# A change to a kernel

A Trainium2 kernel in raw Bass. Each change is traced through the code before it is run; then its result is given, and at the end why.

## The inputs

From the reference program:

~~~python
kernel_name = 'mk_gnn_resnorm_d2_gnn_r8_6e7853'
~~~

The reference program's inputs, by name, type and shape:

~~~text
x: float32 [6250, 128]
src: int32 [200000]
dst: int32 [200000]
edge_attr_32: float32 [200000, 32]
edge_weight: float32 [200000]
node_vec: float32 [6250]
L0_gnn_time_w: float32 [32]
L0_gnn_time_b: float32 [32]
L0_gnn_Wx: float32 [128, 128]
L0_gnn_bx: float32 [128]
L0_gnn_Wq: float32 [128, 128]
L0_gnn_bq: float32 [128]
L0_gnn_Wk: float32 [128, 128]
L0_gnn_bk: float32 [128]
L0_gnn_Wv: float32 [128, 128]
L0_gnn_bv: float32 [128]
L0_gnn_We: float32 [128, 64]
L0_gnn_W_ac: float32 [128, 128]
L0_gnn_b_ac: float32 [128]
L1_gnn_We1: float32 [256, 128]
L1_gnn_be1: float32 [128]
L1_gnn_We2: float32 [128, 128]
L1_gnn_be2: float32 [128]
L1_gnn_Wn1: float32 [256, 128]
L1_gnn_bn1: float32 [128]
L1_gnn_Wn2: float32 [128, 128]
L1_gnn_bn2: float32 [128]
~~~

## The kernel

This version passes the check below. Parts that the changes do not touch are left out, as marked.

~~~python
from contextlib import ExitStack
from math import pi
import concourse.bass as bass
from concourse import mybir
F32 = mybir.dt.float32
BF16 = mybir.dt.bfloat16
I32 = mybir.dt.int32
ALU = mybir.AluOpType
ACT = mybir.ActivationFunctionType
AX_X = mybir.AxisListType.X
P = 128
D = 128
FE = 32
J = 8
CH = P * J
HALF = CH // 2
W = 80
SLOTS = 7
AHEAD = 3
FROM = 14
G = 512
# ... lines 22 to 27 stand in the diff
EPS = 1.0e-5
GAMMA = 0.1
def gnn_kernel(nc, x, src, dst, edge_attr, edge_weight, node_vec, time_w, time_b, Wx, bx, Wq, bq, Wk, bk,
               Wv, bv, We, W_ac, b_ac, We1, be1, We2, be2, Wn1, bn1, Wn2, bn2, out):
    N = x.shape[0]
    E = src.shape[0]
    NCH = -(-E // CH)
    LAST = E - CH
    DUP = NCH * CH - E
    SKIP = DUP // P
    TURNS = NCH // SLOTS
    GROUPS = TURNS - FROM
# ... lines 40 to 46 left out
    assert NCH % SLOTS == 0 and TURNS > 1 and REST and FULL // GB == NG - 1
    h_table = nc.dram_tensor("h_table", [NP, ROW], F32)
# ... lines 49 to 54 left out
    with ExitStack() as whole:
        def sb(name, shape, dt=F32, ctx=whole):
            return ctx.enter_context(nc.sbuf_tensor(name, shape, dt))
        def sem(name, ctx=whole):
            return ctx.enter_context(nc.semaphore(name))
        def val(eng, v):
            return v if isinstance(v, int) else eng.snap(v)
        def again(eng, s, v):
            if not isinstance(v, int) or v > 0:
                eng.wait_ge(s, v)
        ident = sb("ident", [P, P])
        ones = sb("ones", [P, P])
        iota_row = sb("iota_row", [P, W])
# ... lines 68 to 79 left out
        passed = sem("passed")
# ... lines 81 to 112 left out
        wk = sb("wk", [P, D], ctx=layer0)
        we_bk = sb("we_bk", [P, A2], ctx=layer0)
        bq_c = sb("bq_c", [P, 1], ctx=layer0)
        with ExitStack() as ctx:
# ... lines 117 to 213 left out
            def _(e):
# ... lines 215 to 218 left out
                def turn_x(g, k):
# ... lines 220 to 226 left out
                    for b in range(GB):
                        mm = e.transpose(p_xT[k][:, b * P:(b + 1) * P], rows[:, b, :], ident[:, :])
                    mm.then_inc(xT_full, 1)
                def make_h(g, k):
# ... lines 231 to 237 left out
                    for b in range(GB):
                        mm = e.matmul(p_rows[k][:, b * D:(b + 1) * D], xT[k][:, b * P:(b + 1) * P], wxT[:, :], start=True, stop=True)
# ... lines 240 to 282 left out
            def _(e):
# ... lines 284 to 325 left out
                e.tensor_scalar(span_r[:, BAD + GROUPS - 1:BAD + GROUPS], ends_b[:, GROUPS - 1:GROUPS], -1.0, float(LAST_BLOCK + W - 1),
                                ALU.mult, ALU.add).then_inc(ends_done, 1)
                e.tensor_scalar(block_f[:, :], ends_b[:, :], -float(GB), 0.0, ALU.add, ALU.max).then_inc(ends_done, 1)
                e.wait_ge(ends_done, 13)
                e.tensor_copy(block_i[:, :], block_f[:, :]).then_inc(ends_done, 1)
                e.tensor_reduce(span_m[:, :], span_r[:, :], AX_X, ALU.max).then_inc(ends_done, 1)
# ... lines 332 to 337 left out
        def move_windows(rows_in):
            with ExitStack() as ctx:
# ... lines 340 to 347 left out
                def _(e):
                    e.tensor_scalar(start_b[:, :], start_b[:, :], float(W), float(N), ALU.add, ALU.min).then_inc(moved, 1)
# ... lines 350 to 355 left out
        def pick(e, index):
            return e.value_load(start_i[0:1, bass.ds(index, 1)], min_val=0, max_val=N)
        def shift(c, k):
            return c[0] + (c[1] + k) // SLOTS, (c[1] + k) % SLOTS
        def number(c):
            return c[0] * SLOTS + c[1]
        def is_last(c):
            return isinstance(c[0], int) and number(c) == NCH - 1
        def is_first(c):
            return isinstance(c[0], int) and number(c) == 0
        def gathered_before(c):
            return c[0] * (16 * J)
        def gathered(c):
            return gathered_before(c) + (16 * J - (16 * SKIP if is_last(c) else 0))
        def chunks(e, run, apart_first=None, grouped=None, ahead=0):
            for u in range(SLOTS):
                (apart_first or run)((0, u))
            before = FROM + ahead if grouped else TURNS - 1
# ... lines 374 to 376 left out
            if grouped:
                with e.Fori(0, TURNS - 1 - before) as k:
                    for u in range(SLOTS):
                        grouped((k + before, u), k)
            for u in range(SLOTS):
                if grouped:
                    grouped((TURNS - 1, u), TURNS - 1 - before)
# ... lines 384 to 391 stand in the diff
            feat = [sb(f"feat{k}", [P, J, FE], ctx=ctx) for k in range(SLOTS)]
            qk_win = [sb(f"qk_win{k}", [P, W], ctx=ctx) for k in range(SLOTS)]
            qk_two = [sb(f"qk_two{k}", [P, 2, W], ctx=ctx) for k in range(SLOTS)]
# ... lines 395 to 401 stand in the diff
            other = sb("other", [P, J, W], BF16, ctx=ctx)
            heT1 = sb("heT1", [P, CH], ctx=ctx)
            heT2 = sb("heT2", [P, HALF], ctx=ctx)
            scores_k = [sb(f"score{k}", [P, J, W], ctx=ctx) for k in range(3)]
            top_j = sb("top_j", [P, W], ctx=ctx)
# ... lines 407 to 422 stand in the diff
            loaded = [sem(f"loaded{k}") for k in range(SLOTS)]
# ... lines 424 to 427 left out
            q_done = early_sem("q_done")
            k1_full = early_sem("k1_full")
            k1_done = early_sem("k1_done")
            k2_full = early_sem("k2_full")
# ... lines 432 to 435 left out
            turns_w_done = sem("turns_w_done")
# ... lines 437 to 442 stand in the diff
            turn_full = [sem(f"turn_full{q}") for q in range(3)]
# ... lines 444 to 455 left out
            fade_done = sem("fade_done")
# ... lines 457 to 463 stand in the diff
            fixed = sem("fixed0")
            READY = 3 * SLOTS + 3
            with ExitStack() as c2:
                block = c2.enter_context(nc.Block())
# ... lines 468 to 479 stand in the diff
            def layer0_round(r):
                at_first = isinstance(r, int)
                base = r * TURNS
                with ExitStack() as c2:
                    block = c2.enter_context(nc.Block())
                    def count(c):
                        return (c[0] + base) * SLOTS + c[1]
                    def third(c):
                        return c[1] % 2 if c[1] < SLOTS - 1 else 2
                    def prob_of(c):
# ... lines 490 to 495 stand in the diff
                            at, seen = val(e, g * G), val(e, g + 1)
                            e.wait_ge(k1_done, seen)
                            e.wait_ge(k2_done, seen)
                            e.sem_inc(passed, 1)
                            e.dma_start(qk_table[:, :, bass.ds(at, G)], qk[k][:, :, :]).then_inc(qk_out[k], 16)
                        def load_window(c):
                            u = c[1]
                            start = pick(e, number(c))
                            e.dma_start(qk_win[u][:, :], qk_table[:, 0, bass.ds(start, W)]).then_inc(win_in[u], 16)
                            for k in range(2):
                                e.dma_start(qk_two[u][k:P:2, k, :], qk_table[0:2 * FE, 1, bass.ds(start, W)]).then_inc(win_in[u], 16)
                            e.dma_start(top_d[u][W:W + 1, :, :], qk_table[2 * FE:A2, 1, bass.ds(start, W)].unsqueeze(1).broadcast_to([1, 2, W])).then_inc(win_in[u], 16)
                        def load_src(c):
                            u = c[1]
                            at = LAST if is_last(c) else val(e, number(c) * CH)
                            by_p = "(j p) -> p j" if is_last(c) else "(p j) -> p j"
                            again(e, rows_in[u], val(e, gathered_before(c)))
                            e.sem_inc(passed, 1)
                            with nc.allow_non_contiguous_dma(reason="order of the last chunk's edges"):
                                e.dma_start(src_i[u][:, :], src[bass.ds(at, CH)].rearrange(by_p, j=J)).then_inc(src_in[u], 16)
                        def load_src_ahead(c):
                            i, u = c
                            if not (isinstance(i, int) and number(c) + AHEAD >= NCH):
                                load_src(shift(c, AHEAD))
                        def load_edges(c):
# ... lines 521 to 524 left out
                            e.sem_inc(passed, 1)
                            with nc.allow_non_contiguous_dma(reason="order of the last chunk's edges"):
                                e.dma_start(when[u][:, :], edge_weight[bass.ds(at, CH)].rearrange(by_p, j=J)).then_inc(loaded[u], 16)
                                e.dma_start(feat[u][:, :, :], edge_attr[bass.ds(at, CH), :].rearrange("(j p) f -> p j f" if is_last(c) else "(p j) f -> p j f", j=J)).then_inc(loaded[u], 16)
# ... lines 529 to 541 left out
                        if at_first:
# ... lines 543 to 547 left out
                            e.wait_ge(ready, READY)
# ... lines 549 to 555 left out
                    def _(e):
                        def gather(c):
                            u = c[1]
                            e.wait_ge(src_in[u], val(e, (c[0] + base) * 16 + 16))
                            e.sem_inc(passed, 1)
                            again(e, sum_full, val(e, count(c) - SLOTS + 1))
                            e.sem_inc(passed, 1)
                            for j in range(SKIP if is_last(c) else 0, J):
                                e.indirect_dma_start(
                                    out=he[u][:, j, 0:ROW], out_offset=None, in_=h_table[:, :],
# ... lines 566 to 568 left out
                    def _(e):
                        def turn(c):
                            u = c[1]
                            n = count(c)
                            n0, n1 = val(e, n), val(e, n + 1)
# ... lines 574 to 580 stand in the diff
                                for k in range(4):
                                    mm = e.transpose(p_turn[h][:, k * P:(k + 1) * P], he[u][:, 4 * h + k, 1:ROW], ident[:, :])
                                mm.then_inc(turn_full[h], 1)
                        def scores(c):
                            u = c[1]
                            n = count(c)
# ... lines 587 to 589 left out
                            for h in range(2):
                                e.wait_ge(turn_done[h], n1)
                                again(e, masked[h], n0)
                                for k in (0, 2):
                                    pair = (4 * h + k) // 2
                                    e.matmul(p_score[h][:, k:k + 2, :], heT2[:, pair * P:(pair + 1) * P], qk_two[u][:, :, :], start=True, stop=False)
                                    for j in (4 * h + k, 4 * h + k + 1):
                                        mm = e.matmul(p_score[h][:, j % 4, :], heT1[:, j * P:(j + 1) * P], qk_win[u][:, :], start=False, stop=(j % 2 == 1))
                                mm.then_inc(score_full[h], 1)
                        def turn_top(c):
                            n = count(c)
                            e.wait_ge(top_j_done, val(e, n + 1))
                            again(e, top_n_done, val(e, n))
                            e.transpose(p_topT, top_j[:, :], ident[:, :]).then_inc(topT_full, 1)
                        def spread_top(c):
                            e.wait_ge(top_d_done, val(e, count(c) + 1))
                            again(e, level_done, val(e, count(c)))
                            e.matmul(p_tops, ones[0:W + 1, :], top_d[c[1]][:, :, :], start=True, stop=True).then_inc(top_full, 1)
                        def sums(c):
                            u = c[1]
# ... lines 610 to 630 stand in the diff
                            again(e, q_done, val(e, g - 1))
                            e.matmul(p_turn[k][:, :], wqT[:, :], hT[:, bass.ds(at, G)], start=True, stop=True).then_inc(q_full, 1)
                        def make_qk(g, k):
# ... lines 634 to 642 stand in the diff
                            e.wait_ge(k1_done, NG)
                            e.wait_ge(k2_done, NG)
                        turn((0, 0))
                        scores((0, 0))
# ... lines 647 to 663 stand in the diff
                            for q in (2, 0, 1):
                                again(e, score_full[1], n0)
                                e.wait_ge(turn_full[q], n1)
                                e.sem_inc(passed, 1)
                                to = heT2[:, :] if q == 2 else heT1[:, q * HALF:(q + 1) * HALF]
                                e.activation(to, p_turn[q][:, :], ACT.Copy).then_inc(turn_done[q], 1)
                        def exps(c):
                            n = count(c)
                            n0, n1 = val(e, n), val(e, n + 1)
                            prob = prob_of(c)
                            start = pick(e, number(c))
# ... lines 675 to 696 stand in the diff
                            e.sem_inc(passed, 1)
                            e.activation(qk[k][0:A2, 1, :], p_turn[3][0:A2, :], ACT.Copy, scale=SCALE).then_inc(k2_done, 1)
                        e.wait_ge(ready, READY)
                        if at_first:
                            pipelined(e, (0, copy_q), (1, copy_k2))
# ... lines 702 to 709 stand in the diff
                            i, u = c
                            n1 = val(e, count(c) + 1)
                            e.wait_ge(loaded[u], val(e, (c[0] + base) * 48 + 48))
                            e.wait_ge(rows_in[u], val(e, gathered(c)))
                            e.tensor_tensor(gap[:, :], he[u][:, :, 0:1].rearrange("p j o -> p (j o)"), when[u][:, :], ALU.subtract).then_inc(gap_done, 1)
                            e.wait_ge(gap_done, n1)
# ... lines 716 to 730 stand in the diff
                            n = count(c)
                            n0, n1 = val(e, n), val(e, n + 1)
                            e.wait_ge(loaded[u], val(e, (i + base) * 48 + 48))
                            if is_last(c):
# ... lines 735 to 738 left out
                            e.tensor_scalar(in_win[:, :], dst_c[u][:, :], start_b[:, bass.ds(number(c), 1)], None, ALU.subtract).then_inc(in_win_done, 1)
                        def others(c):
                            n = count(c)
# ... lines 742 to 745 left out
                            e.tensor_tensor(other[:, :, :], in_win[:, :].unsqueeze(2).broadcast_to([P, J, W]),
                                            p_iota.unsqueeze(1).broadcast_to([P, J, W]), ALU.not_equal).then_inc(other_done, 1)
                        def masks(c):
                            n = count(c)
# ... lines 750 to 752 left out
                            for h in range(2):
                                e.wait_ge(score_full[h], n1)
                                e.scalar_tensor_tensor(out=score_of(c)[:, 4 * h:4 * h + 4, :], in0=other[:, 4 * h:4 * h + 4, :], scalar=NEVER,
                                                       in1=p_score[h][:, :, :], op0=ALU.mult, op1=ALU.add).then_inc(masked[h], 1)
                            for h in range(2):
                                e.wait_ge(masked[h], n1)
                            e.tensor_reduce(top_j[:, :], score_of(c)[:, :, :].rearrange("p j w -> p w j"), AX_X, ALU.max).then_inc(top_j_done, 1)
                        def tops_of_nodes(c):
                            e.wait_ge(topT_full, val(e, count(c) + 1))
                            e.tensor_reduce(top_n[:, :], p_topT, AX_X, ALU.max).then_inc(top_n_done, 1)
                        def diagonals(c):
                            e.wait_ge(top_n_done, val(e, count(c) + 1))
                            e.tensor_scalar(top_d[c[1]][0:W, 0, :], ident[0:W, 0:W], top_n[:, 0:1], None, ALU.mult).then_inc(top_d_done, 1)
# ... lines 766 to 776 stand in the diff
                            n0, n1 = val(e, n), val(e, n + 1)
                            again(e, kept_top, n0)
                            e.wait_ge(top_full, n1)
                            before = tops_so_far[:, bass.ds(start, W)]
                            e.tensor_tensor(top[:, :], before, p_top, ALU.max).then_inc(top_done, 1)
                            e.wait_ge(top_done, n1)
                            e.tensor_tensor(level, top[:, :], p_qbk, ALU.subtract).then_inc(level_done, 1)
                            again(e, fade_done, n0)
                            e.tensor_tensor(rise[:, :], before, top[:, :], ALU.subtract).then_inc(rise_done, 1)
                            again(e, sum_full, val(e, n - 1))
                            e.wait_ge(level_done, n1)
                            e.tensor_tensor(prob_of(c)[:, :, :], score_of(c)[:, :, :], level.unsqueeze(1).broadcast_to([P, J, W]),
                                            ALU.subtract).then_inc(below_done, 1)
                        def fades(c, start):
                            n = count(c)
                            n0, n1 = val(e, n), val(e, n + 1)
# ... lines 793 to 805 stand in the diff
                            pick_start(c)
                            tops_of_nodes(c)
# ... lines 808 to 818 stand in the diff
                                masks(shift(c, 1))
                        def copy_k1(g, k):
                            again(e, qk_out[k], val(e, (g - k) * 8))
                            e.wait_ge(k1_full, val(e, g + 1))
                            e.tensor_scalar(qk[k][:, 0, :], p_turn[2][:, :], SCALE, None, ALU.mult).then_inc(k1_done, 1)
                        e.wait_ge(ready, READY)
                        if at_first:
                            pipelined(e, (1, copy_k1))
                            e.wait_ge(k2_done, NG)
                            e.tensor_copy(p_iota, iota_row[:, :]).then_inc(fixed, 1)
                            e.tensor_copy(p_tb, tb_b[:, :]).then_inc(fixed, 1)
                            e.wait_ge(fixed, 2)
                        phases((0, 0))
                        phases((0, 1))
                        places((0, 0))
# ... lines 834 to 843 stand in the diff
            layer0_round(0)
            spread_out = nc.values_load(span_i[0:1, 0:1], min_val=0, max_val=N)
            with nc.If(spread_out >= W):
# ... lines 847 to 849 left out
                with ExitStack() as c2:
                    block = c2.enter_context(nc.Block())
# ... lines 852 to 858 left out
        with ExitStack() as c2:
            block = c2.enter_context(nc.Block())
# ... lines 861 to 874 left out
        with ExitStack() as ctx:
            X = sb("X", [P, BLOCKS, D], ctx=ctx)
# ... lines 877 to 982 left out
            def _(e):
# ... lines 984 to 991 left out
                def turn_out(g, k):
                    e.wait_ge(s["outT_done"], val(e, g + 1))
                    again(e, s["y_done"], val(e, g))
                    for b in range(GB):
                        mm = e.transpose(p_out[:, b * P:(b + 1) * P], outT[k][:, b * P:(b + 1) * P], ident[:, :])
                    mm.then_inc(s["out_full"], 1)
                def turn_x1(g, k):
                    e.wait_ge(s["xn_done"], val(e, g + 1))
                    again(e, s["x1T_done"], val(e, g))
                    for b in range(GB):
                        mm = e.transpose(p_x1[:, b * P:(b + 1) * P], xn[k][:, b, :], ident[:, :])
                    mm.then_inc(s["x1_full"], 1)
                def tables(g, k):
# ... lines 1005 to 1008 left out
                    for i, (p, full, done) in enumerate(((p_p, "p_full", "p_done"), (p_r, "r_full", "r_done"))):
                        again(e, s[done], n0)
                        for b in range(GB):
                            mm = e.matmul(p[:, b * D:(b + 1) * D], x1T_g[k][:, b * P:(b + 1) * P], we1[:, i, :], start=True, stop=True)
# ... lines 1013 to 1053 left out
            def _(e):
                def pres(g, k):
# ... lines 1056 to 1062 left out
                    e.tensor_tensor(pre[:, :], p_anti[:, :], mean_v[:, :], ALU.add).then_inc(s["pre_done"], 1)
                def add_update(g, k):
# ... lines 1065 to 1068 left out
                    e.tensor_tensor(h2[:, :], hT[:, bass.ds(at, G)], upd[:, :], ALU.add).then_inc(s["h2_done"], 1)
                def moments(g, k):
# ... lines 1071 to 1079 left out
                    e.tensor_tensor(y[k][:, :, :], X[:, bass.ds(blk, GB), :], p_out[:, :].rearrange("p (b d) -> p b d", d=D), ALU.add).then_inc(s["y_done"], 1)
# ... lines 1081 to 1086 left out
                    e.sem_inc(passed, 1)
# ... lines 1088 to 1090 left out
                def normal(g, k):
# ... lines 1092 to 1098 left out
                    for b in range(GB):
                        op = e.tensor_scalar(xn[k][:, b, :], y[k][:, b, :], mv[k][:, b, 0:1], rstd[:, b:b + 1], ALU.subtract, ALU.mult)
                    op.then_inc(s["xn_done"], 1)
                def copy_r(g, k):
                    e.wait_ge(s["r_full"], val(e, g + 1))
                    again(e, r_out_d[k], val(e, (g - k) * 8))
                    e.tensor_tensor(r_rows[k][:, :, :], p_r[:, :].rearrange("p (b d) -> p b d", d=D),
                                    be1_b[:, :].unsqueeze(1).broadcast_to([P, GB, D]), ALU.add).then_inc(s["r_done"], 1)
                e.wait_ge(den_io, 32)
                e.tensor_scalar(den_e[:, :], den[:, :], 1.0e-16, None, ALU.add).then_inc(s["den_done"], 1)
# ... lines 1109 to 1116 left out
        with ExitStack() as ctx:
            msg = [sb(f"msg{k}", [P, J, D], ctx=ctx) for k in range(SLOTS)]
            src_i = [sb(f"src1_{k}", [P, J], I32, ctx=ctx) for k in range(SLOTS)]
            dst_c = [sb(f"dst1_{k}", [P, J], I32, ctx=ctx) for k in range(SLOTS)]
# ... lines 1121 to 1127 stand in the diff
            hid = sb("hid", [P, G], ctx=ctx)
            y = sb("y_last", [P, GB, D], ctx=ctx)
# ... lines 1130 to 1133 left out
            o_rows = sb("o_last", [P, GB, D], ctx=ctx)
            hotT = sb("hotT", [W, J, P], ctx=ctx)
# ... lines 1136 to 1142 stand in the diff
            src_in = [sem(f"src1_in{k}") for k in range(SLOTS)]
            rows_in = [sem(f"rows1_in{k}") for k in range(SLOTS)]
            in_win_done = sem("in_win_done")
            hot_done = sem("hot_done")
            hotT_done = sem("hotT_done")
# ... lines 1148 to 1151 left out
            sum_full = sem("sum1_full")
            added = sem("added1")
            added2 = sem("added2")
            cut_done = sem("cut1_done")
            fixed = sem("fixed1")
# ... lines 1157 to 1167 left out
            def store_out(e, n, b):
                e.wait_ge(o_done, val(e, n + 2))
                e.sem_inc(passed, 1)
# ... lines 1171 to 1176 left out
            def hidden(e, n, b, half):
# ... lines 1178 to 1183 left out
                mm = e.matmul(to, be2n[:, :], acc[0:1, 1, bass.ds(at, 2 * P)], start=False, stop=True)
                if half == 1:
                    mm.then_inc(hid_full, 1)
            def mesh(e, n):
                e.wait_ge(hid_done, val(e, n + 2))
                e.wait_ge(y_done, val(e, n + 1))
                for k in range(GB):
                    mm = e.matmul(p_mesh[:, k * D:(k + 1) * D], hid[:, k * P:(k + 1) * P], wn2[:, :], start=True, stop=True)
                mm.then_inc(mesh_full, 1)
            def relu_hidden(e, n):
                e.wait_ge(hid_full, val(e, n + 1))
                e.sem_inc(passed, 1)
                e.activation(hid[:, :], p_hid[:, :], ACT.Relu, bias=bn1_c[:, 0:1]).then_inc(hid_done, 1)
            def roots(e, n):
                e.wait_ge(mv_done, val(e, n + 1))
                e.sem_inc(passed, 1)
# ... lines 1200 to 1228 left out
            def layer1_round(r):
                at_first = isinstance(r, int)
                base = r * TURNS
                with ExitStack() as c2:
                    block = c2.enter_context(nc.Block())
                    def count(c):
                        return (c[0] + base) * SLOTS + c[1]
# ... lines 1236 to 1296 left out
                    def _(e):
                        def edges(c):
# ... lines 1299 to 1302 left out
                            for h in range(2):
                                again(e, both_done[h], n0)
                                for j in range(4 * h, 4 * h + 4):
                                    mm = e.matmul(p_edge[h][:, j % 4, :], hotT[:, j, :], r_win[u][:, :], start=True, stop=True)
                                mm.then_inc(edge_full[h], 1)
                        def sums(c):
# ... lines 1309 to 1317 left out
                            for h in range(2):
                                mm = e.matmul(p_count[:, :], ones[:, 0:1], hot[u][:, 4 * h:4 * h + 4, :].rearrange("p j w -> p (j w)"),
# ... lines 1320 to 1332 left out
                        e.wait_ge(fixed, 3)
# ... lines 1334 to 1339 left out
                        if at_first:
                            e.wait_ge(added, NCH)
                            e.wait_ge(added2, NCH)
                            apart_tensor(e, GROUPS, LAST_BLOCK)
                    @block.scalar
                    def _(e):
                        def relus(c):
                            u = c[1]
                            e.wait_ge(both_done[1], val(e, count(c) + 1))
                            e.sem_inc(passed, 1)
# ... lines 1350 to 1366 left out
                    def _(e):
                        def hots(c):
                            i, u = c
                            n = count(c)
                            n0, n1 = val(e, n), val(e, n + 1)
                            e.wait_ge(loaded[u], val(e, (i + base) * 48 + 48))
                            again(e, hot_done, n0)
                            if is_last(c):
                                e.memset(dst_c[u][:, 0:DUP // P], -1).then_inc(cut_done, 1)
                                e.memset(dst_c[u][0:DUP % P, DUP // P:DUP // P + 1], -1).then_inc(cut_done, 1)
                                e.memset(dst_row[u][:, 0:DUP], -1).then_inc(cut_done, 1)
                                e.wait_ge(cut_done, val(e, r * 3 + 3))
# ... lines 1379 to 1389 stand in the diff
                            e.wait_ge(rows_in[u], val(e, gathered(c)))
                            for h in range(2):
                                e.wait_ge(edge_full[h], n1)
                                part = msg[u][:, 4 * h:4 * h + 4, :]
                                e.tensor_tensor(part, part, p_edge[h][:, :, :], ALU.add).then_inc(both_done[h], 1)
                        def add(c):
                            n = count(c)
                            n0, n1 = val(e, n), val(e, n + 1)
                            start = pick(e, number(c))
                            again(e, added, n0)
                            again(e, added2, n0)
                            e.wait_ge(sum_full, n1)
                            here = acc[:, 0, bass.ds(start, W)]
                            e.tensor_tensor(here, here, p_sum[:, :], ALU.add).then_inc(added, 1)
                            e.tensor_reduce(counts[:, :], p_count[:, :].rearrange("o (j w) -> o w j", w=W), AX_X, ALU.add).then_inc(counted, 1)
                            e.wait_ge(counted, n1)
                            here = acc[0:1, 1, bass.ds(start, W)]
                            e.tensor_tensor(here, here, counts[:, :], ALU.add).then_inc(added2, 1)
                        def step(c):
                            if not is_last(c):
                                hots(shift(c, 1))
                            boths(c)
# ... lines 1412 to 1421 stand in the diff
                            if c[1] == 5:
# ... lines 1423 to 1432 left out
                        add((TURNS - 1, SLOTS - 1))
# ... lines 1434 to 1438 left out
            with nc.If(spread_out >= W):
# ... lines 1440 to 1442 left out
                with ExitStack() as c2:
                    block = c2.enter_context(nc.Block())
# ... lines 1445 to 1493 left out
~~~

## The check

Each version is built for the chip and then run in the instruction-level simulator with its race detector on. The run must end, and the outputs must be finite and agree with the reference within bounds. A version can fail by a data race, a semaphore race, a deadlock, NaN or inf, wrong values, a read of memory that it has not written, or a refusal by the build. The simulator fills memory that was never written with NaN and refuses most reads of bytes that still belong to an earlier tile.

## Change 1, to the kernel above

~~~diff
--- before.py
+++ after.py
@@ -22,6 +22,7 @@
 GB = G // P
 ROW = 1 + D
 A2 = 2 * FE + 1
+WIDE = ROW + A2
 NEVER = -1.0e30
 LOW = -1.0e20
 ROUND = 1.5 * 2.0**23
@@ -384,8 +385,8 @@
                 else:
                     run((TURNS - 1, u))
         with ExitStack() as ctx:
-            he = [sb(f"he{k}", [P, J, ROW], ctx=ctx) for k in range(SLOTS)]
-            rest = [sb(f"rest{k}", [P, J // 2, A2, 2], ctx=ctx) for k in range(SLOTS)]
+            he = [sb(f"he{k}", [P, J, WIDE], ctx=ctx) for k in range(SLOTS)]
+            rests = [sb(f"rest{k}", [P, J // 2, 2 * FE, 2], ctx=ctx) for k in range(3)]
             src_i = [sb(f"src_i{k}", [P, J], I32, ctx=ctx) for k in range(SLOTS)]
             dst_c = [sb(f"dst_c{k}", [P, J], I32, ctx=ctx) for k in range(SLOTS)]
             when = [sb(f"when{k}", [P, J], ctx=ctx) for k in range(SLOTS)]
@@ -395,7 +396,6 @@
             top_d = [sb(f"top_d{k}", [W + 1, 2, W], ctx=ctx) for k in range(SLOTS)]
             gap = sb("gap", [P, J], ctx=ctx)
             dist = sb("dist", [P, J], ctx=ctx)
-            turns_w = sb("turns_w", [P, J // 2, FE, 2], ctx=ctx)
             turns = sb("turns", [P, J // 2, FE, 2], ctx=ctx)
             turns_r = sb("turns_r", [P, J // 2, FE, 2], ctx=ctx)
             in_win = sb("in_win", [P, J], BF16, ctx=ctx)
@@ -407,16 +407,18 @@
             top_n = sb("top_n", [W, 1], ctx=ctx)
             top = sb("top", [P, W], ctx=ctx)
             rise = sb("rise", [P, W], ctx=ctx)
-            fade = sb("fade", [P, W], ctx=ctx)
+            fades_k = [sb(f"fade{k}", [P, W], ctx=ctx) for k in range(3)]
+            sumT = sb("sumT", [W, D + A2], ctx=ctx)
             prob_0 = sb("prob", [P, J * W], ctx=ctx)
-            qT = [sb(f"qT{k}", [P, G], ctx=ctx) for k in range(2)]
+            qT = [heT1[:, k * G:(k + 1) * G] for k in range(2)]
             qk_flat = [sb(f"qk{k}", [P, 2 * G], ctx=ctx) for k in range(2)]
             qk = [flat[:, :].rearrange("p (k g) -> p k g", k=2) for flat in qk_flat]
             probs = [flat[:, 0:J * W].rearrange("p (j w) -> p j w", w=W) for flat in (prob_0, *qk_flat)]
             p_turn = [ctx.enter_context(nc.psum_tensor(f"p_turn{k}", [P, 512], F32)) for k in range(4)]
             level, p_iota, p_tb = p_turn[3][:, 0:W], p_turn[3][:, W:2 * W], p_turn[3][:, 2 * W:2 * W + FE]
             p_score = [ctx.enter_context(nc.psum_tensor(f"p_score{k}", [P, J // 2, W], F32)) for k in range(2)]
-            p_sum = ctx.enter_context(nc.psum_tensor("p_sum", [P, 2, W], F32))
+            p_sums = ctx.enter_context(nc.psum_tensor("p_sum", [P, 2 * W + D + A2], F32))
+            p_sumT, p_sum = p_sums[0:W, 2 * W:2 * W + D + A2], p_sums[:, 0:2 * W].rearrange("p (k w) -> p k w", k=2)
             p_small = ctx.enter_context(nc.psum_tensor("p_small", [P, P + 2 * W], F32))
             p_topT, p_tops = p_small[0:W, 0:P], p_small[:, P:P + 2 * W]
             p_top, p_qbk = p_small[:, P:P + W], p_small[:, P + W:P + 2 * W]
@@ -437,6 +439,7 @@
             turns_done = sem("turns_done")
             turns_r_done = sem("turns_r_done")
             phase_done = sem("phase_done")
+            feat_done = sem("feat_done")
             he_done = sem("he_done")
             in_win_done = sem("in_win0_done")
             other_done = sem("other_done")
@@ -457,7 +460,10 @@
             prob_done = sem("prob_done")
             kept_top = sem("kept_top")
             faded = sem("faded")
+            wide_done = sem("wide_done")
             sum_full = sem("sum_full")
+            sumT_done = sem("sumT_done")
+            back_full = sem("back_full")
             added = sem("added")
             cut_done = sem("cut_done")
             ready = sem("ready")
@@ -468,12 +474,12 @@
                 @block.gpsimd
                 def _(e):
                     for k in range(SLOTS):
-                        e.memset(rest[k][:, :, A2 - 1:A2, :], 1.0).then_inc(ready, 1)
+                        e.memset(he[k][:, :, WIDE - 1:WIDE], 1.0).then_inc(ready, 1)
                     for k in range(2):
                         e.memset(qk[k][:, 1, :], 0.0).then_inc(ready, 1)
                 @block.vector
                 def _(e):
-                    e.memset(p_sum[:, :, :], 0.0).then_inc(ready, 1)
+                    e.memset(p_sum, 0.0).then_inc(ready, 1)
                     for k in range(SLOTS):
                         e.memset(qk_two[k][:, :, :], 0.0).then_inc(ready, 1)
                         e.memset(top_d[k][:, :, :], 0.0).then_inc(ready, 1)
@@ -490,6 +496,12 @@
                         return probs[third(c)]
                     def score_of(c):
                         return scores_k[third(c)]
+                    def rest_of(c):
+                        return rests[third(c)]
+                    def fade_of(c):
+                        return fades_k[third(c)]
+                    def behind(c, k):
+                        return not (isinstance(c[0], int) and number(c) < k)
                     @block.sync
                     def _(e):
                         def store_qk(g, k):
@@ -574,7 +586,7 @@
                             e.wait_ge(he_done, n1)
                             again(e, turn_done[2], n0)
                             for k in range(J // 2):
-                                mm = e.transpose(p_turn[2][:, k * P:(k + 1) * P], rest[u][:, k, 0:2 * FE, :].rearrange("p f q -> p (f q)"), ident[:, :])
+                                mm = e.transpose(p_turn[2][:, k * P:(k + 1) * P], rest_of(c)[:, k, :, :].rearrange("p f q -> p (f q)"), ident[:, :])
                             mm.then_inc(turn_full[2], 1)
                             for h in range(2):
                                 again(e, turn_done[h], n0)
@@ -610,21 +622,28 @@
                             prob = prob_of(c)
                             n = count(c)
                             e.wait_ge(prob_done, val(e, n + 1))
+                            e.wait_ge(wide_done, val(e, n + 1))
+                            again(e, sumT_done, val(e, n))
+                            for j in range(J):
+                                mm = e.matmul(p_sumT, prob[:, j, :], he[u][:, j, 1:WIDE], start=(j == 0), stop=(j == J - 1))
+                            mm.then_inc(sum_full, 1)
+                        def turn_back(c):
+                            n = count(c)
+                            e.wait_ge(sumT_done, val(e, n + 1))
                             again(e, added, val(e, n))
-                            for j in range(J):
-                                e.matmul(p_sum[:, 0, :], he[u][:, j, 1:ROW], prob[:, j, :], start=(j == 0), stop=(j == J - 1))
-                            for j in range(J):
-                                mm = e.matmul(p_sum[0:A2, 1, :], rest[u][:, j // 2, :, j % 2], prob[:, j, :], start=(j == 0), stop=(j == J - 1))
-                            mm.then_inc(sum_full, 1)
+                            e.transpose(p_sum[:, 0, :], sumT[:, 0:D], ident[0:W, 0:W])
+                            e.transpose(p_sum[0:A2, 1, :], sumT[:, D:D + A2], ident[0:W, 0:W]).then_inc(back_full, 1)
                         def step(c):
                             if not is_first(c):
                                 spread_top(shift(c, -1))
                             turn_top(c)
                             if not is_last(c):
                                 scores(shift(c, 1))
-                                if not is_last(shift(c, 1)):
-                                    turn(shift(c, 2))
-                            if not is_first(c) and not is_first(shift(c, -1)):
+                            if behind(c, 3):
+                                turn_back(shift(c, -3))
+                            if not is_last(c) and not is_last(shift(c, 1)):
+                                turn(shift(c, 2))
+                            if behind(c, 2):
                                 sums(shift(c, -2))
                         def make_q(g, k):
                             at = place(e, g, G)
@@ -634,9 +653,9 @@
                             before = val(e, g)
                             e.wait_ge(q_done, val(e, g + 1))
                             again(e, k1_done, before)
-                            e.matmul(p_turn[2][:, :], wk[:, :], qT[k][:, :], start=True, stop=True).then_inc(k1_full, 1)
+                            e.matmul(p_turn[2][:, :], wk[:, :], qT[k], start=True, stop=True).then_inc(k1_full, 1)
                             again(e, k2_done, before)
-                            e.matmul(p_turn[3][0:A2, :], we_bk[:, :], qT[k][:, :], start=True, stop=True).then_inc(k2_full, 1)
+                            e.matmul(p_turn[3][0:A2, :], we_bk[:, :], qT[k], start=True, stop=True).then_inc(k2_full, 1)
                         e.wait_ge(ready, READY)
                         if at_first:
                             pipelined(e, (0, make_q), (1, make_qk))
@@ -647,17 +666,33 @@
                         turn((0, 1))
                         chunks(e, step)
                         spread_top((TURNS - 1, SLOTS - 1))
+                        turn_back((TURNS - 1, SLOTS - 3))
                         sums((TURNS - 1, SLOTS - 2))
+                        turn_back((TURNS - 1, SLOTS - 2))
                         sums((TURNS - 1, SLOTS - 1))
+                        turn_back((TURNS - 1, SLOTS - 1))
                     @block.scalar
                     def _(e):
                         def times(c):
                             u = c[1]
+                            rest = rest_of(c)
                             e.wait_ge(phase_done, val(e, count(c) + 1))
                             e.sem_inc(passed, 1)
-                            e.activation(rest[u][:, :, 0:FE, :], feat[u][:, :, :].rearrange("p (k q) f -> p k f q", q=2), ACT.Copy)
-                            part = rest[u][:, :, FE:2 * FE, :]
+                            e.activation(rest[:, :, 0:FE, :], feat[u][:, :, :].rearrange("p (k q) f -> p k f q", q=2), ACT.Copy).then_inc(feat_done, 1)
+                            part = rest[:, :, FE:2 * FE, :]
                             e.activation(part, part, ACT.Sin, scale=-2.0 * pi).then_inc(he_done, 1)
+                        def widen(c):
+                            e.wait_ge(feat_done, val(e, count(c) + 1))
+                            e.wait_ge(he_done, val(e, count(c) + 1))
+                            e.sem_inc(passed, 1)
+                            e.activation(he[c[1]][:, :, ROW:ROW + 2 * FE].rearrange("p (k q) f -> p k f q", q=2), rest_of(c)[:, :, :, :], ACT.Copy).then_inc(wide_done, 1)
+                        def copy_sums(c):
+                            n = count(c)
+                            e.wait_ge(sum_full, val(e, n + 1))
+                            e.sem_inc(passed, 1)
+                            again(e, back_full, val(e, n))
+                            e.sem_inc(passed, 1)
+                            e.activation(sumT[:, :], p_sumT, ACT.Copy).then_inc(sumT_done, 1)
                         def copy_turns(c):
                             n = count(c)
                             n0, n1 = val(e, n), val(e, n + 1)
@@ -675,22 +710,26 @@
                             e.wait_ge(below_done, n1)
                             e.sem_inc(passed, 1)
                             e.activation(prob[:, :, :], prob[:, :, :], ACT.Exp).then_inc(prob_done, 1)
-                            again(e, faded, n0)
-                            e.sem_inc(passed, 1)
-                            e.activation(fade[:, :], rise[:, :], ACT.Exp).then_inc(fade_done, 1)
+                            again(e, faded, val(e, n - 1))
+                            e.sem_inc(passed, 1)
+                            e.activation(fade_of(c)[:, :], rise[:, :], ACT.Exp).then_inc(fade_done, 1)
                             e.activation(tops_so_far[:, bass.ds(start, W)], top[:, :], ACT.Copy).then_inc(kept_top, 1)
                         def step(c):
                             if not is_last(c):
                                 copy_turns(shift(c, 1))
-                                if not is_last(shift(c, 1)):
-                                    times(shift(c, 2))
+                            if behind(c, 3):
+                                copy_sums(shift(c, -3))
+                            if not is_last(c) and not is_last(shift(c, 1)):
+                                times(shift(c, 2))
                             if not is_first(c):
                                 exps(shift(c, -1))
+                            if not is_last(c) and not is_last(shift(c, 1)):
+                                widen(shift(c, 2))
                         def copy_q(g, k):
                             again(e, k2_full, val(e, g - 1))
                             e.wait_ge(q_full, val(e, g + 1))
                             e.sem_inc(passed, 1)
-                            e.activation(qT[k][:, :], p_turn[k][:, :], ACT.Identity, bias=bq_c[:, 0:1]).then_inc(q_done, 1)
+                            e.activation(qT[k], p_turn[k][:, :], ACT.Identity, bias=bq_c[:, 0:1]).then_inc(q_done, 1)
                         def copy_k2(g, k):
                             again(e, qk_out[k], val(e, (g - k) * 8))
                             e.wait_ge(k2_full, val(e, g + 1))
@@ -702,8 +741,13 @@
                         times((0, 0))
                         times((0, 1))
                         copy_turns((0, 0))
+                        widen((0, 0))
+                        widen((0, 1))
                         chunks(e, step)
+                        copy_sums((TURNS - 1, SLOTS - 3))
                         exps((TURNS - 1, SLOTS - 1))
+                        copy_sums((TURNS - 1, SLOTS - 2))
+                        copy_sums((TURNS - 1, SLOTS - 1))
                     @block.vector
                     def _(e):
                         def phases(c):
@@ -716,15 +760,17 @@
                             e.scalar_tensor_tensor(out=dist[:, :], in0=gap[:, :], scalar=-1.0, in1=gap[:, :], op0=ALU.mult,
                                                    op1=ALU.max).then_inc(dist_done, 1)
                             e.wait_ge(dist_done, n1)
-                            e.tensor_tensor(turns_w[:, :, :, :], dist[:, :].rearrange("p (k q) -> p k q", q=2).unsqueeze(2).broadcast_to([P, J // 2, FE, 2]),
+                            e.tensor_tensor(turns[:, :, :, :], dist[:, :].rearrange("p (k q) -> p k q", q=2).unsqueeze(2).broadcast_to([P, J // 2, FE, 2]),
                                             tw_b[:, :].unsqueeze(1).unsqueeze(3).broadcast_to([P, J // 2, FE, 2]), ALU.mult).then_inc(turns_w_done, 1)
                             e.wait_ge(turns_w_done, n1)
-                            e.tensor_tensor(turns[:, :, :, :], turns_w[:, :, :, :], p_tb.unsqueeze(1).unsqueeze(3).broadcast_to([P, J // 2, FE, 2]),
+                            e.tensor_tensor(turns[:, :, :, :], turns[:, :, :, :], p_tb.unsqueeze(1).unsqueeze(3).broadcast_to([P, J // 2, FE, 2]),
                                             ALU.add).then_inc(turns_done, 1)
                             e.wait_ge(turns_done, n1)
                             e.tensor_scalar(turns_r[:, :, :, :], turns[:, :, :, :], ROUND, None, ALU.add).then_inc(turns_r_done, 1)
                             e.wait_ge(turns_r_done, n1)
-                            e.scalar_tensor_tensor(out=rest[u][:, :, FE:2 * FE, :], in0=turns_r[:, :, :, :], scalar=-ROUND,
+                            again(e, turn_full[2], val(e, count(c) - 1))
+                            again(e, wide_done, val(e, count(c) - 1))
+                            e.scalar_tensor_tensor(out=rest_of(c)[:, :, FE:2 * FE, :], in0=turns_r[:, :, :, :], scalar=-ROUND,
                                                    in1=turns[:, :, :, :], op0=ALU.add, op1=ALU.subtract).then_inc(phase_done, 1)
                         def places(c):
                             i, u = c
@@ -766,11 +812,11 @@
                         starts = {}
                         def pick_start(c):
                             if is_first(c):
-                                starts[2] = starts[3] = None
+                                starts[2] = starts[3] = starts[4] = None
                             elif c[1] == 0:
-                                starts[3], starts[2] = pick(e, number(shift(c, -3))), pick(e, number(shift(c, -2)))
+                                starts[4], starts[3], starts[2] = (pick(e, number(shift(c, -k))) for k in (4, 3, 2))
                             else:
-                                starts[3], starts[2] = starts[2], starts[1]
+                                starts[4], starts[3], starts[2] = starts[3], starts[2], starts[1]
                             starts[1] = None if is_first(c) else pick(e, number(shift(c, -1)))
                         def belows(c, start):
                             n = count(c)
@@ -793,13 +839,15 @@
                             here = acc[:, :, bass.ds(start, W)]
                             again(e, added, n0)
                             e.wait_ge(fade_done, n1)
-                            e.tensor_tensor(here, here, fade[:, :].unsqueeze(1).broadcast_to([P, 2, W]), ALU.mult).then_inc(faded, 1)
+                            e.tensor_tensor(here, here, fade_of(c)[:, :].unsqueeze(1).broadcast_to([P, 2, W]), ALU.mult).then_inc(faded, 1)
                         def add(c, start):
                             n1 = val(e, count(c) + 1)
                             here = acc[:, :, bass.ds(start, W)]
                             e.wait_ge(faded, n1)
-                            e.wait_ge(sum_full, n1)
-                            e.tensor_tensor(here, here, p_sum[:, :, :], ALU.add).then_inc(added, 1)
+                            e.wait_ge(back_full, n1)
+                            if not is_last(c):
+                                e.wait_ge(sumT_done, val(e, count(c) + 2))
+                            e.tensor_tensor(here, here, p_sum, ALU.add).then_inc(added, 1)
                         def step(c):
                             if not is_last(c) and not is_last(shift(c, 1)):
                                 phases(shift(c, 2))
@@ -808,11 +856,11 @@
                             if not is_last(c):
                                 places(shift(c, 1))
                             diagonals(c)
+                            if behind(c, 4):
+                                add(shift(c, -4), starts[4])
+                            if behind(c, 3):
+                                fades(shift(c, -3), starts[3])
                             if not is_first(c):
-                                if not is_first(shift(c, -1)):
-                                    if not is_first(shift(c, -2)):
-                                        add(shift(c, -3), starts[3])
-                                    fades(shift(c, -2), starts[2])
                                 belows(shift(c, -1), starts[1])
                             if not is_last(c):
                                 others(shift(c, 1))
@@ -834,10 +882,12 @@
                         others((0, 0))
                         masks((0, 0))
                         chunks(e, step)
+                        add((TURNS - 1, SLOTS - 4), starts[3])
+                        fades((TURNS - 1, SLOTS - 3), starts[2])
+                        last_start = pick(e, NCH - 1)
+                        belows((TURNS - 1, SLOTS - 1), last_start)
                         add((TURNS - 1, SLOTS - 3), starts[2])
                         fades((TURNS - 1, SLOTS - 2), starts[1])
-                        last_start = pick(e, NCH - 1)
-                        belows((TURNS - 1, SLOTS - 1), last_start)
                         add((TURNS - 1, SLOTS - 2), starts[1])
                         fades((TURNS - 1, SLOTS - 1), last_start)
                         add((TURNS - 1, SLOTS - 1), last_start)
@@ -1121,7 +1171,6 @@
             r_win = [sb(f"r_win{k}", [W, D], ctx=ctx) for k in range(SLOTS)]
             hot = [sb(f"hot{k}", [P, J, W], ctx=ctx) for k in range(SLOTS)]
             dst_row = [sb(f"dst_row{k}", [W, CH], I32, ctx=ctx) for k in range(SLOTS)]
-            node_c = sb("node_c", [W, 1], ctx=ctx)
             node_sq = sb("node_sq", [W, W], ctx=ctx)
             in_win = sb("in_win1", [P, J], ctx=ctx)
             counts = sb("counts1", [1, W], ctx=ctx)
@@ -1136,7 +1185,8 @@
             p_edge = [ctx.enter_context(nc.psum_tensor(f"p_edge{k}", [P, 4, D], F32)) for k in range(2)]
             p_sum = ctx.enter_context(nc.psum_tensor("p_sum1", [P, W], F32))
             p_count = ctx.enter_context(nc.psum_tensor("p_count", [1, J // 2 * W], F32))
-            p_iota = ctx.enter_context(nc.psum_tensor("p_iota", [P, W], F32))
+            p_nodes = ctx.enter_context(nc.psum_tensor("p_iota", [P, W + 1], F32))
+            p_iota, p_node = p_nodes[:, 0:W], p_nodes[0:W, W:W + 1]
             p_hid = ctx.enter_context(nc.psum_tensor("p_hid", [P, 512], F32))
             p_mesh = ctx.enter_context(nc.psum_tensor("p_mesh", [P, 512], F32))
             loaded = [sem(f"loaded1_{k}") for k in range(SLOTS)]
@@ -1379,11 +1429,11 @@
                             e.tensor_scalar(in_win[:, :], dst_c[u][:, :], start_b[:, bass.ds(number(c), 1)], None, ALU.subtract).then_inc(in_win_done, 1)
                             e.wait_ge(in_win_done, n1)
                             e.tensor_tensor(hot[u][:, :, :], in_win[:, :].unsqueeze(2).broadcast_to([P, J, W]),
-                                            p_iota[:, :].unsqueeze(1).broadcast_to([P, J, W]), ALU.is_equal).then_inc(hot_done, 1)
+                                            p_iota.unsqueeze(1).broadcast_to([P, J, W]), ALU.is_equal).then_inc(hot_done, 1)
                             again(e, edge_full[1], n0)
                             row_j = "w (j p) -> w j p" if is_last(c) else "w (p j) -> w j p"
-                            e.tensor_scalar(hotT[:, :, :], dst_row[u][:, :].rearrange(row_j, j=J), start_b[0:W, bass.ds(number(c), 1)], node_c[:, 0:1],
-                                            ALU.subtract, ALU.is_equal).then_inc(hotT_done, 1)
+                            e.scalar_tensor_tensor(out=hotT[:, :, :], in0=dst_row[u][:, :].rearrange(row_j, j=J), scalar=start_b[0:W, bass.ds(number(c), 1)],
+                                                   in1=p_node.unsqueeze(2).broadcast_to([W, J, P]), op0=ALU.subtract, op1=ALU.is_equal).then_inc(hotT_done, 1)
                         def boths(c):
                             i, u = c
                             n1 = val(e, count(c) + 1)
@@ -1412,10 +1462,10 @@
                             if not is_first(c):
                                 add(shift(c, -1))
                         if at_first:
-                            e.tensor_copy(p_iota[:, :], iota_row[:, :]).then_inc(fixed, 1)
+                            e.tensor_copy(p_iota, iota_row[:, :]).then_inc(fixed, 1)
                             e.tensor_tensor(node_sq[:, :], ident[0:W, 0:W], iota_row[0:W, :], ALU.mult).then_inc(fixed, 1)
                             e.wait_ge(fixed, 2)
-                            e.tensor_reduce(node_c[:, :], node_sq[:, :], AX_X, ALU.add).then_inc(fixed, 1)
+                            e.tensor_reduce(p_node, node_sq[:, :], AX_X, ALU.add).then_inc(fixed, 1)
                             e.wait_ge(fixed, 3)
                         def step_grouped(c, k):
                             step(c)
~~~

### Trace

1. Hunks in order.
 - Constants: `WIDE = ROW + A2` = 129 + 65 = 194.
 - Buffers: `he` grows to [P, 8, 194]; seven `rest` become three `rests` without the ones column; `turns_w` goes; `fade` becomes three; `sumT` [80, 193] is new; `qT` becomes two halves of `heT1`.
 - PSUM: `p_sums` holds `p_sum` and `p_sumT`.
 - Semaphores: `feat_done`, `wide_done`, `sumT_done`, `back_full`.
 - Setup block: the ones memset moves to `he`.
 - Helpers: `rest_of`, `fade_of`, `behind`.
 - Tensor queue: `turn`, `sums`, new `turn_back`, step and tail.
 - Scalar queue: `times`, new `widen` and `copy_sums`, `exps`, order.
 - Vector queue: `phases`, `pick_start`, `fades`, `add`, step and tail.
 - Layer 1: `node_c` becomes the PSUM column `p_node`; `hotT` is made by `scalar_tensor_tensor`.

2. Shapes. `he[u][:, j, 1:WIDE]` has 193 columns = D + A2. The stationary `prob[:, j, :]` is [128, 80], so the result is [80, 193], which is `p_sumT`. Columns 1..128 come from the gather, 129..192 from `widen` (`ROW:ROW + 2 * FE`), and 193 from the memset at `WIDE - 1`. All are written, in the old A2 order. `ready` receives 7 + 2 + 1 + 14 = 24 = `3 * SLOTS + 3`. Closed.

3. PSUM. `p_sums` is 160 + 193 = 353 fp32 = 1412 bytes, one bank; the layer's banks remain 4 + 2 + 1 + 1 = 8. Does a start flag disturb another group in this bank? The Trainium skill (PSUM) says `first_mm` clears bits over the bank and leaves data. The eight matmuls of `sums` run with nothing of this bank between them, and the transposes do not accumulate. Rows 65..127 of `p_sum[:, 1, :]` keep the memset zero. The transposes take [80, 128] and [80, 65] with an 80×80 identity, giving [128, 80] and [65, 80]. Closed.

4. Now three engines share that bank: can two meet there? Tensor order is `turn_back(c)`, `sums(c+1)`, `turn_back(c+1)`.
 - Vector `add(c)` waits for `back_full` n1 and `e.wait_ge(sumT_done, val(e, count(c) + 2))`, so it starts after `sums(c+1)` and after scalar `copy_sums(c+1)`.
 - `turn_back(c+1)` waits `added` ≥ c+1, hence `add(c)` has ended before the next tensor write.
 - `copy_sums(c)` waits for `sum_full` n+1, and `turn_back(c)` waits for `sumT_done` n+1.
 - The last chunk's `add` omits the extra wait, but no later sum exists in that block.
The +2 wait is exactly what keeps the vector read away from both others. No conflict.

5. `sumT` reuse: `copy_sums(c)` waits `back_full` ≥ c, the second transpose of c−1. The skill states that matmuls complete in program order, so one increment covers both transposes.

6. Does that +2 wait close a cycle? Middle step c.
 - Vector `add(c-4)` needs `copy_sums(c-3)`, which on scalar follows only `copy_turns(c+1)`.
 - `copy_turns(c+1)` needs `turn(c+1)` and `copy_sums(c-3)` needs `sums(c-3)`, both from tensor step c−1.
 - `sums(c-3)` needs `exps(c-3)`, scalar step c−2, and `widen(c-3)`, earlier still.
 - Tensor step c−1 also holds `turn_back(c-4)`, which needs `add(c-5)`, vector step c−1, reached after `turn_top(c-1)`, which tensor issues earlier in that step.
 - That `add(c-5)` needs `copy_sums(c-4)`, scalar step c−1, whose own needs are tensor step c−2.
 - Vector `belows(c-1)` needs `sum_full` ≥ c−2, `sums(c-3)`. Scalar `exps(c-1)` needs `faded` ≥ c−2, `fades(c-3)`, which vector issues before `belows(c-1)`.
Each wait points backwards.

7. Start and end. Steps 0, 1, 2 omit `turn_back`, `copy_sums` and `add` through `behind`. Step 3 does `copy_sums(0)` and `turn_back(0)`; step 4 does `add(0)`. Call the last chunk L.
 - Tensor tail: `spread_top(L)`, `turn_back(L-2)`, `sums(L-1)`, `turn_back(L-1)`, `sums(L)`, `turn_back(L)`.
 - Scalar tail: `copy_sums(L-2)`, `exps(L)`, `copy_sums(L-1)`, `copy_sums(L)`.
 - Vector tail: `add(L-3)`, `fades(L-2)`, `belows(L)`, `add(L-2)`, `fades(L-1)`, `add(L-1)`, `fades(L)`, `add(L)`.
 - `add(L-3)` frees `turn_back(L-2)`; `belows(L)` needs `spread_top(L)`, first in the tensor tail; `add(L-2)` needs `copy_sums(L-1)`, fed by `sums(L-1)`; `add(L-1)` needs `copy_sums(L)`, fed by `sums(L)` after `turn_back(L-1)`, which needs `add(L-2)`.
All met. Every chunk is copied, turned back and added once.

8. Window starts. At chunk 4 `starts[4]` is the start picked at step 1 as chunk 0's. At slot 0 of a later turn `shift(c, -4)` gives slot 3 of the turn before. After the last step `starts[3], [2], [1]` are L−3, L−2, L−1, matching the tail. Order on `acc` remains fade c, add c, fade c+1.

9. Three `rests`: `third` gives 0,1,0,1,0,1,2, so the shortest reuse is two chunks. `phases(c)` waits `turn_full[2]` and `wide_done` ≥ n−1, both readers of chunk c−2. The feature half is written by `times(c)` after `phase_done`, hence after the same readers. For `phases(c+2)` at step c this asks `widen(c)`, scalar step c−2; chunks 0 and 1 are widened before the loop, so chunk 2 finds its value 1. `widen` waits for `feat_done` and `he_done`, which covers its reads on the same engine.

10. `widen(c+2)` writes slot u of `he`, last read by `sums(c-5)`. Scalar has already waited `sum_full` for chunk c−3 in `copy_sums(c-3)`; ordered. The gather writes 0:ROW, other bytes.

11. Three fades: `exps(c)` waits `faded` ≥ n−1, the reader of c−2, the shortest reuse. Closed. `turns` in place: the mult is followed by a wait on `turns_w_done`, and the add writes each element where it read it. The mult itself overwrites `turns` after the previous chunk's final reader, with `dist_done` of a later vector instruction waited between them; the skill says this queue is strict FIFO.

12. `qT` in `heT1`: two 512-column halves of 1024. The first other writer is `copy_turns((0, 0))`, after `turn_full`, which the tensor queue increments after all `make_qk` matmuls. `copy_q`'s own wait on `k2_full` is unchanged. Closed.

13. Layer 1. `p_node` is [80, 1] inside an 81-column bank, written by a vector fp32 `tensor_reduce` and followed by `e.wait_ge(fixed, 3)`. The new instruction has in0 in SBUF, a [80, 1] SBUF scalar and in1 in PSUM: one PSUM tensor, all starting at partition 0. The int32 in0 converts to fp32, and (dst − start) == node is the old formula. `unsqueeze(2).broadcast_to([W, J, P])` expands [80, 1, 1]. Other uses of `node_c` would be in lines left out; none is printed.

14. Space per partition in layer 0: +14560 (`he`), −14560 + 6144 (`rests`), −1024, +640, +772, −4096 = +2436 bytes. The total cannot be formed because declarations are left out. Four semaphores are added; that total is likewise hidden.

15. No fault follows from the printed lines. The riskiest access is the vector read of `p_sum` in the bank of `p_sumT`; it is closed by the wait on `sumT_done` at `count(c) + 2` together with `added` before the next `turn_back`. What remains is the small unseen space growth. The forecast is a pass.

Verdict before the run: it passes the check (chance of passing: 81 in 100).

### Result

The version passed the check. It also gave the right result on a Trainium2 chip.

## Why change 1 passed

A near version failed with a data race:

~~~text
PsumBankConflict: PSUM bank conflict (core 0): DVE READ(p_sum) and the earlier Activation READ(p_sum) both use PSUM bank 6, partitions 0-31, and nothing orders them: the earlier instruction is Activation instruction #127 and engine DVE is only synchronized with Activation instructions through #119.
Prior Instruction I-3615 : ACT Activation out=[dt.float32@sumT_set:[[193, 80], [1, 193]]] in=[dt.float32@p_sum_set+160:[[353, 80], [1, 193]], 0, 1, 0] func=ActivationFunctionType.Copy  update:S[sumT_done]++1
[cut]
~~~

From that version to this one:

~~~diff
--- before.py
+++ after.py
@@ -847,5 +847,5 @@
                             e.wait_ge(back_full, n1)
                             if not is_last(c):
-                                e.wait_ge(sum_full, val(e, count(c) + 2))
+                                e.wait_ge(sumT_done, val(e, count(c) + 2))
                             e.tensor_tensor(here, here, p_sum, ALU.add).then_inc(added, 1)
                         def step(c):
~~~

The riskiest place is the PSUM bank that `p_sum` and `p_sumT` now share in `p_sums`. Tensor writes both, the scalar engine reads `p_sumT` in `copy_sums`, and the vector engine reads `p_sum` in `add`. The deciding rule, from the Trainium skill's PSUM page and from the message, is that two engines need ordering per bank and quadrant, reads against reads included, whatever the columns.

In this version `add(c)` waits `e.wait_ge(sumT_done, val(e, count(c) + 2))`. That value comes only when `copy_sums(c+1)` has completed. Since `copy_sums(c+1)` itself waited for `sums(c+1)`, the tensor write is covered too. The next tensor write to the bank, `turn_back(c+1)`, waits `added`.

The near version waited `sum_full` at the same count. That orders `add(c)` after the matmuls of `sums(c+1)`, but the same increment releases `copy_sums(c+1)`, so both reads may run together. Its message names this pair: "DVE READ(p_sum) and the earlier Activation READ(p_sum)", the latter reading `p_sum_set+160` into `sumT_set` and incrementing `sumT_done`, in bank 6, partitions 0-31, with the vector engine synchronized only through scalar instruction #119 and not #127.

The trace in hindsight. The forecast was right. Step 4 decided it: it names the three engines in the bank and closes the pair with the `sumT_done` wait, which the near version lacked, and with `added`, which both versions have.

Step 7 is right: `add(L-3)` frees `turn_back(L-2)`, and the rest of the tail agrees with the code. Step 11 is right too: its `faded` count n−1 covers chunk c−2. 

Step 13 rested on left-out lines for other uses of `node_c`, and step 14 for the space and semaphore totals; the pass settles all three doubts.

To carry over. When two regions read by different engines are moved into one PSUM bank, check that each read waits for the other engine's completed read, not only for the tensor write that releases both.
